# A change to a kernel

A Trainium2 kernel in Tile for eight cores. Each change is traced through the code before it is run; then its result is given, and at the end why.

## The inputs

From the reference program:

~~~python
kernel_name = 'mk_seq_preln_d1_jaxref_r4_a699bd'
~~~

The reference program's inputs, by name, type and shape, before any split over the cores:

~~~text
L0_attn_x: bfloat16 [8, 1024, 256]
L0_attn_w_qkva: bfloat16 [768, 256]
L0_attn_gamma: bfloat16 [256]
L0_ffn_router_w: bfloat16 [256, 8]
L0_ffn_w0_kernel: bfloat16 [8, 256, 1368]
L0_ffn_w1_kernel: bfloat16 [8, 256, 1368]
L0_ffn_wo_kernel: bfloat16 [8, 1368, 256]
~~~

## The kernel

This version passes the check below. Parts that the changes do not touch are left out, as marked.

~~~python
from contextlib import ExitStack
import concourse.bass as bass
import concourse.tile as tile
from concourse import mybir
from concourse.libnrt import (
    PhysicalAddress,
    get_dma_mask_from_physical,
    logical_to_physical_core_id,
)
F32 = mybir.dt.float32
F16 = mybir.dt.float16
BF16 = mybir.dt.bfloat16
# ... lines 13 to 16 left out
ACTF = mybir.ActivationFunctionType
ET = mybir.EngineType
X = mybir.AxisListType.X
T = 1024
D = 256
H = 1368
E = 8
C = 256
KT = T // 128
HC = 11
LN_EPS = 1e-5
# ... lines 28 to 31 left out
def kernel(tc, ins, outs):
    nc = tc.nc
    x_d = ins["L0_attn_x"]
    wq_d = ins["L0_attn_w_qkva"]
    gm_d = ins["L0_attn_gamma"]
    rw_d = ins["L0_ffn_router_w"]
    w0_d = ins["L0_ffn_w0_kernel"]
    w1_d = ins["L0_ffn_w1_kernel"]
    wo_d = ins["L0_ffn_wo_kernel"]
    out = outs[0]
    with (
# ... lines 43 to 48 stand in the diff
        xr = x_d[0].rearrange("(k p) d -> p k d", p=128)
        for q in range(4):
            eng = nc.sync if q % 2 == 0 else nc.scalar
            eng.dma_start(out=xs[:, 2 * q : 2 * q + 2, :], in_=xr[:, 2 * q : 2 * q + 2, :])
        wq = bp.tile([128, 6, D], BF16, name="wq")
        nc.sync.dma_start(out=wq[:], in_=wq_d[:, :].rearrange("(c p) d -> p c d", p=128))
        gm = cp.tile([128, 2], F32, name="gm")
        nc.gpsimd.dma_start(out=gm[:], in_=gm_d[:].rearrange("(p j) -> p j", j=2))
        rwb = cp.tile([128, 2, E], BF16, name="rwb")
        nc.scalar.dma_start(out=rwb[:], in_=rw_d[:, :].rearrange("(p j) e -> p j e", j=2))
        w0s, w1s, wos = [], [], []
        def load_expert(e):
            w0 = wp.tile([128, 2, H], BF16, name="w0")
            w1 = wp.tile([128, 2, H], BF16, name="w1")
            wo = wp.tile([128, HC, D], BF16, name="wo")
# ... lines 64 to 70 left out
            w0s.append(w0)
            w1s.append(w1)
            wos.append(wo)
        xn = bp.tile([128, T, 2], BF16, name="xn")
        x1td = bp.tile([128, KT, D], F32, name="x1td")
        accd = tc.dram_tile([T + 256, D], F32, name="accd")
        mv = cp.tile([128, KT, 2], F32, name="mv")
        mv2 = cp.tile([128, KT, 2], F32, name="mv2")
        rstd = cp.tile([128, KT], F32, name="rstd")
        lg = cp.tile([128, KT, E], F32, name="lg")
        oh = cp.tile([128, 2, KT, E], BF16, name="oh")
        mx = cp.tile([128, KT, 8], F32, name="mx")
        ix = cp.tile([128, KT, 8], U32, name="ix")
        ec = cp.tile([128, 2, KT], F32, name="ec")
# ... lines 85 to 95 stand in the diff
            one = cp.tile([128, 1], F32, name="one")
            nc.vector.memset(one[:], 1.0)
            dummy = cp.tile([128, 4], F32, name="dummy")
            nc.scalar.activation(dummy[:, 0:1], one[:], ACTF.Sigmoid)
            mhalf = cp.tile([128, KT], F32, name="mhalf")
            nc.vector.memset(mhalf[:], -0.5)
            ones256 = cp.tile([128, 128], BF16, name="ones256")
            nc.vector.memset(ones256[:], 1.0 / D)
            onesb = cp.tile([128, 128], BF16, name="onesb")
            nc.vector.memset(onesb[:], 1.0)
# ... lines 106 to 108 left out
            idb = ib[:, 0, 0:128]
            nc.gpsimd.memset(idb, 0.0)
            nc.gpsimd.affine_select(
                out=idb, in_=idb, compare_op=ALU.not_equal, fill=1.0, base=0,
                pattern=[[-1, 128]], channel_multiplier=1,
# ... lines 114 to 116 left out
            nc.vector.tensor_copy(idf, idb)
            trif = cp.tile([128, 128], F32, name="trif")
            nc.gpsimd.memset(trif[:], 1.0)
            nc.gpsimd.affine_select(
                out=trif[:], in_=trif[:], compare_op=ALU.is_gt, fill=0.0, base=0,
                pattern=[[1, 128]], channel_multiplier=-1,
            )
            io8 = cp.tile([128, E], F32, name="io8")
            nc.gpsimd.iota(io8[:], pattern=[[1, E]], base=0, channel_multiplier=0, allow_small_or_imprecise_dtypes=True)
            tok2 = cp.tile([128, 2 * KT], F16, name="tok2")
            nc.gpsimd.iota(tok2[:], pattern=[[0, 2], [128, KT]], base=0, channel_multiplier=1, allow_small_or_imprecise_dtypes=True)
            dum = cp.tile([128, 24], F32, name="dum")
            nc.gpsimd.iota(dum[:], pattern=[[0, 8], [128, 3]], base=T, channel_multiplier=1, allow_small_or_imprecise_dtypes=True)
            def warm_up(n, tag):
                pw_ = pp.tile([128, 512], F32, name="pwarm", tag=tag, bufs=4)
                for i in range(n):
                    nc.tensor.matmul(pw_[:], lhsT=warm[:, 0:128], rhs=warm[:], start=True, stop=True)
            warm_up(8, "att")
            h = ap_.tile([128, KT, D], F32, name="h")
# ... lines 136 to 138 left out
            def stats1(k):
                st = cp.tile([128, 6], F32, name=f"st{k}")
                nc.vector.bn_stats(out=st[:], in_=xs[:, k, :])
                return lambda: nc.vector.bn_aggr(out=mv[:, k, :], in_=st[:])
            def scale1(f):
                ks = slice(f * 4, f * 4 + 4)
                nc.vector.tensor_scalar(vfl[:, ks], mv[:, ks, 1], LN_EPS, 1e-24 / D, ALU.add, ALU.mult)
                nc.vector.tensor_tensor(vfl[:, ks], vfl[:, ks], mv[:, ks, 1], ALU.max)
                nc.gpsimd.tensor_tensor(r1[:, ks], vfl[:, ks], mhalf[:, 0:4], ALU.pow)
            def norm1(f):
                ks = slice(f * 4, f * 4 + 4)
# ... lines 150 to 152 left out
                if f == 0:
                    nc.gpsimd.tensor_scalar(
                        h[:, 3, :], xs[:, 3, :], mv[:, 3, 0:1], r1[:, 3:4], ALU.subtract, ALU.mult
                    )
                for k in range(f * 4, f * 4 + on_dve):
                    nc.vector.tensor_scalar(
                        h[:, k, :], xs[:, k, :], mv[:, k, 0:1], r1[:, k : k + 1], ALU.subtract, ALU.mult
                    )
                for k in range(f * 4 + 2, f * 4 + 4) if f == 1 else ():
                    nc.scalar.activation(
                        h[:, k, :], xs[:, k, :], ACTF.Identity, bias=nmr[:, k : k + 1], scale=r1[:, k : k + 1]
                    )
            hhi = ap_.tile([128, 2, T], BF16, name="hhi")
            hlo = ap_.tile([128, 2, T], BF16, name="hlo")
            def turn(f, j):
                ph = pp.tile([128, 512], F32, name="ph", tag="tp", bufs=4)
                for kk in range(4):
                    nc.tensor.transpose(ph[:, kk * 128 : (kk + 1) * 128], h[:, f * 4 + kk, j::2], idf)
                return ph
            def split(f, j, ph):
                sl = slice(f * 512, (f + 1) * 512)
                nc.scalar.activation(hhi[:, j, sl], ph[:], ACTF.Copy, scale=gm[:, j : j + 1])
                nc.vector.scalar_tensor_tensor(
                    hlo[:, j, sl], ph[:], gm[:, j : j + 1], hhi[:, j, sl], ALU.mult, ALU.subtract
# ... lines 177 to 182 left out
            wT = ap_.tile([128, 2, 3 * D], BF16, name="wT")
            for j in range(2):
                pw = pp.tile([128, 3 * D], BF16, name="pw", tag="tp", bufs=4)
                for c in range(6):
                    nc.tensor.transpose(pw[:, c * 128 : (c + 1) * 128], wq[:, c, j::2], idb)
                nc.scalar.copy(wT[:, j, :], pw[:])
            warm_up(4, "att")
            norm1(0)
            aggs.append(stats1(7))
# ... lines 192 to 197 left out
            load_expert(0)
            trib = cp.tile([128, 128], BF16, name="trib")
            nc.gpsimd.tensor_copy(trib[:], trif[:])
            io16 = cp.tile([128, 136], F16, name="io16")
            nc.gpsimd.iota(io16[:], pattern=[[16, 136]], base=0, channel_multiplier=0, allow_small_or_imprecise_dtypes=True)
            io128 = cp.tile([128, 24], F16, name="io128")
            nc.gpsimd.iota(io128[:], pattern=[[128, 24]], base=0, channel_multiplier=0, allow_small_or_imprecise_dtypes=True)
            nio = cp.tile([128, 128], F16, name="nio")
            nc.gpsimd.iota(nio[:], pattern=[[-1, 128]], base=0, channel_multiplier=0, allow_small_or_imprecise_dtypes=True)
# ... lines 207 to 212 stand in the diff
                load_expert(e)
            norm1(1)
            def proj(f, s, jj):
                sl = slice(f * 512, (f + 1) * 512)
                ps = pp.tile([128, 512], F32, name="pj", tag="att", bufs=4)
                n = 0
                for src in (hhi, hlo):
                    for j in range(2):
                        nc.tensor.matmul(
                            ps[:], lhsT=wT[:, j, s * D + jj : (s + 1) * D : 2], rhs=src[:, j, sl],
# ... lines 223 to 225 left out
                return ps
            def gate_(pa):
                a = ap2.tile([128, 512], F32, name="a")
                nc.scalar.activation(a[:], pa[:], ACTF.Sigmoid)
                return a
            ys = [[None, None], [None, None]]
            def scan(f, jj, a, pkv):
                y = ap2.tile([128, 512], F32, name=f"y{jj}")
                nc.vector.tensor_tensor_scan(
                    y[:], a[:], pkv[:], 0.0 if f == 0 else ys[0][jj][:, 511:512], ALU.mult, ALU.add
# ... lines 236 to 238 left out
            def outp(f, jj, pq):
                nc.vector.tensor_tensor(qys[f][:, jj, :], ys[f][jj][:], pq[:], ALU.mult)
            xT = ap_.tile([128, 2, T], BF16, name="xT")
            def turn_x(f):
                px = pp.tile([128, 2, 512], BF16, name="px", tag="tp", bufs=4)
                for kk in range(4):
                    for j in range(2):
                        nc.tensor.transpose(px[:, j, kk * 128 : (kk + 1) * 128], xs[:, f * 4 + kk, j::2], idb)
                nc.scalar.copy(xT[:, :, f * 512 : (f + 1) * 512], px[:])
            pa0, k0 = [pp.tile([128, 512], F32, name="pj", tag="att", bufs=4) for _ in range(2)]
            for n, (src, j) in enumerate(((hhi, 0), (hhi, 1), (hlo, 0), (hlo, 1))):
                for ps, sx in ((pa0, 2), (k0, 1)):
                    nc.tensor.matmul(
                        ps[:], lhsT=wT[:, j, sx * D : (sx + 1) * D : 2], rhs=src[:, j, 0:512], start=(n == 0), stop=(n == 3),
# ... lines 253 to 269 left out
            prw = pp.tile([128, E], F32, name="prw", tag="tp", bufs=4)
            for j in range(2):
                nc.tensor.matmul(prw[:], lhsT=ones256[:], rhs=rwb[:, j, :], start=(j == 0), stop=(j == 1))
            rwc = cp.tile([128, 2, E], F32, name="rwc")
            nc.vector.tensor_tensor(rwc[:], rwb[:], prw[:].unsqueeze(1).to_broadcast([128, 2, E]), ALU.subtract)
            rwh = cp.tile([128, 2, E], BF16, name="rwh")
            nc.vector.tensor_copy(rwh[:], rwc[:])
            rwl = cp.tile([128, 2, E], BF16, name="rwl")
            nc.vector.tensor_tensor(rwl[:], rwc[:], rwh[:], ALU.subtract)
# ... lines 279 to 285 left out
            def x_part(k):
                pt = pp.tile([128, 272], F32, name="pt", tag="tp", bufs=4)
                ts = slice(k * 128, (k + 1) * 128)
                for j in range(2):
                    nc.tensor.matmul(
                        pt[:, j * 128 : j * 128 + 136], lhsT=xT[:, j, ts], rhs=ib[:, j, :], start=(j == 0), stop=False, skip_group_check=True
                    )
                for j in range(2):
                    nc.tensor.matmul(
                        pt[:, 128:136], lhsT=xT[:, j, ts], rhs=rwl[:, j, :], start=False, stop=False, skip_group_check=True
                    )
                return pt
            def y_part(k, j, pt):
                f, kk = divmod(k, 4)
                nc.tensor.matmul(
                    pt[:, j * 128 : j * 128 + 136], lhsT=qys[f][:, j, kk * 128 : (kk + 1) * 128], rhs=iff[:, j, :],
                    start=False, stop=(j == 1), skip_group_check=True,
                )
            sums = cp.tile([128, 2, KT], F32, name="sums")
            nmean = cp.tile([128, KT], F32, name="nmean")
            def keep_x1(k, pt):
                nc.scalar.activation(
                    x1td[:, k, :].rearrange("t (p j) -> t j p", j=2),
                    pt[:, 0:272].rearrange("t (j b) -> t j b", j=2)[:, :, 0:128],
                    ACTF.Copy, accum_out=sums[:, 0, k : k + 1],
# ... lines 311 to 325 stand in the diff
                nc.vector.tensor_copy(ec[:, :, ks], ix[:, ks, 0:2].rearrange("p k c -> p c k"))
                nc.vector.tensor_tensor(
                    oh[:, :, ks, :],
                    ec[:, :, ks].unsqueeze(3).to_broadcast([128, 2, 4, E]),
                    io8[:].unsqueeze(1).unsqueeze(1).to_broadcast([128, 2, 4, E]),
                    ALU.is_equal,
                )
            def count(f):
                ks = slice(f * 4, f * 4 + 4)
                if f == 0:
                    nc.tensor.matmul(
                        pc[:].rearrange("p c k e -> p (c k e)"), lhsT=seven[:], rhs=onesb[:], start=True, stop=False, skip_group_check=True
                    )
                nc.tensor.matmul(pc[:, :, ks, :], lhsT=trib[:], rhs=oh[:, :, ks, :], start=False, stop=False, skip_group_check=True)
                for dk in range(1, 4):
                    nc.tensor.matmul(
                        pc[:, :, f * 4 + dk : f * 4 + 4, :], lhsT=onesb[:], rhs=oh[:, :, f * 4 : f * 4 + 4 - dk, :],
                        start=False, stop=(f == 1 and dk == 3), skip_group_check=True,
                    )
                if f == 0:
                    for k in range(4):
                        nc.tensor.matmul(
                            pc[:, :, 4:8, :], lhsT=onesb[:],
                            rhs=oh[:, :, k : k + 1, :].to_broadcast([128, 2, 4, E]),
                            start=False, stop=False, skip_group_check=True,
# ... lines 351 to 383 stand in the diff
                y_part(k, 0, pt)
# ... lines 385 to 397 stand in the diff
            outp(1, 1, pq1)
            count(0)
            pn = pp.tile([128, E], F32, name="pn", tag="att", bufs=4)
            for k in range(4):
                nc.tensor.matmul(pn[:], lhsT=onesb[:], rhs=oh[:, 0, k, :], start=(k == 0), stop=False)
            pts = [x_part(k) for k in range(4, 8)]
# ... lines 404 to 428 stand in the diff
            nc.vector.tensor_tensor(pos[:, 0], pc[:, 0], oh[:, 0], ALU.mult)
            nc.vector.tensor_tensor(
# ... lines 431 to 508 stand in the diff
                    oh1[:, sl, :], nio[:].unsqueeze(1).to_broadcast([128, 2, 128]),
                    l128[:, sl].unsqueeze(2).to_broadcast([128, 2, 128]), ALU.is_equal,
                )
            def slot_cols(half, c):
                sl = slice(8 * half, 8 * half + 8)
                if c == 2:
                    nc.vector.tensor_tensor(
                        o24[:, sl, 2, :], io128[:].unsqueeze(1).to_broadcast([128, 8, 24]),
                        h128[:, sl].unsqueeze(2).to_broadcast([128, 8, 24]), ALU.is_equal,
                    )
                else:
                    val = (tok2[:], gf)[c]
# ... lines 521 to 568 stand in the diff
                        start=(c == 0), stop=(c == HC - 1),
                    )
# ... lines 571 to 592 stand in the diff
            def cmb(e, hf, k):
                nc.tensor.matmul(
# ... lines 595 to 652 stand in the diff
                base = arm.logical - rank
                phys = lambda r: logical_to_physical_core_id(base + r, arm.node_id_4, trn_type="TRN2")
                if rank == 0:
                    def own(eng, a, b):
                        eng.dma_start(
                            out=out[0, a * 128 : b * 128, :].rearrange("(u p) d -> p u d", p=128), in_=mine[:, a:b, :]
                        )
                    own(nc.sync, 0, 2)
                    own(nc.scalar, 2, 4)
                    inc = sum(bin(get_dma_mask_from_physical(phys(r), phys(0))).count("1") for r in range(1, 8))
                    cc.wait_entry_barrier(synchronizes=[every[:]])
                    for k in range(KT):
                        cc.wait_inc(cc.sems[k], inc, acquire=[every[:, k]])
                        eng = nc.sync if k % 2 == 0 else nc.scalar
                        eng.dma_start(
# ... lines 668 to 672 left out
                else:
                    pa = PhysicalAddress.from_phys(phys(0), node_id=arm.node_id_4)
                    for k in range(KT):
                        cc.remote_dma(
                            every[:, k, rank, :], mine[:, k, :], remote_sem=cc.sems[k], pid=pa.pnc, routing_id=pa.rid,
                            dma_engine_mask=get_dma_mask_from_physical(phys(rank), phys(0)),
                        )
~~~

## The check

Each version is built for the chip and then run in the instruction-level simulator with its race detector on. The run must end, and the outputs must be finite and agree with the reference within bounds. A version can fail by a data race, a semaphore race, a deadlock, NaN or inf, wrong values, a read of memory that it has not written, or a refusal by the build. The simulator fills memory that was never written with NaN and refuses most reads of bytes that still belong to an earlier tile. Tile gives a tile its slot at its first write; tiles of one tag take their slots in the order in which the code first writes them, while other ready work may be reordered; a deadlock over slots is found when the kernel is built.

## Change 1, to the kernel above

~~~diff
--- before.py
+++ after.py
@@ -43,6 +43,7 @@
         tc.sbuf_pool(name="const", bufs=1) as cp,
         tc.sbuf_pool(name="wts", bufs=5) as wp,
         tc.sbuf_pool(name="big", bufs=1) as bp,
+        tc.psum_pool(name="ps", bufs=1) as pp,
         ExitStack() as ctx,
     ):
         xs = bp.tile([128, KT, D], BF16, name="xs")
@@ -85,11 +86,11 @@
         idx = cp.tile([128, E, 16], U16, name="idx")
         tg = cp.tile([128, 3, 24], F32, name="tg")
         sidx = cp.tile([128, 24], U32, name="sidx")
+        region = ExitStack()
+        region.enter_context(tc.manual_schedule(engines={ET.PE, ET.Activation, ET.DVE, ET.Pool}))
         with (
             tc.sbuf_pool(name="att", bufs=1) as ap_,
             tc.sbuf_pool(name="att2", bufs=2) as ap2,
-            tc.psum_pool(name="pa", bufs=1) as pp,
-            tc.manual_schedule(engines={ET.PE, ET.Activation, ET.DVE, ET.Pool}),
         ):
             warm = cp.tile([128, 512], BF16, name="warm")
             nc.vector.memset(warm[:], 0.0)
@@ -207,6 +208,9 @@
             nc.gpsimd.tensor_scalar(nio[:], nio[:], 7.5, None, ALU.add)
             zero = cp.tile([128, D], F32, name="zero")
             nc.gpsimd.memset(zero[:], 0.0)
+            sio = cp.tile([128, C], F16, name="sio")
+            nc.gpsimd.iota(sio[:], pattern=[[1, C]], base=0, channel_multiplier=0, allow_small_or_imprecise_dtypes=True)
+            nc.gpsimd.tensor_scalar(sio[:], sio[:], -7.5, None, ALU.add)
             io1k = cp.tile([128, T], F16, name="io1k")
             nc.gpsimd.iota(io1k[:], pattern=[[1, T]], base=0, channel_multiplier=0, allow_small_or_imprecise_dtypes=True)
             for e in range(1, E):
@@ -311,15 +315,10 @@
                 )
                 nc.gpsimd.tensor_scalar(nmean[:, k : k + 1], sums[:, 0, k : k + 1], -1.0 / D, None, ALU.mult)
             def spread(k):
-                junk = ap2.tile([128, D], BF16, name="junk")
+                junk = cp.tile([128, D], BF16, name="junk", bufs=2)
                 nc.scalar.activation(
                     junk[:], x1td[:, k, :], ACTF.Square, bias=nmean[:, k : k + 1], accum_out=sums[:, 1, k : k + 1]
                 )
-            def top2(k, pt):
-                nc.vector.max(out=mx[:, k, :], in_=pt[:, 128:136])
-                def index():
-                    nc.vector.max_index(out=ix[:, k, :], in_max=mx[:, k, :], in_values=pt[:, 128:136])
-                return index
             pc = pp.tile([128, 2, KT, E], F32, name="pc", tag="att", bufs=4)
             def choose(f):
                 ks = slice(f * 4, f * 4 + 4)
@@ -351,33 +350,31 @@
                         )
             var = cp.tile([128, KT], F32, name="var")
             nm2 = cp.tile([128, KT], F32, name="nm2")
-            def scale2(f):
-                ks = slice(f * 4, f * 4 + 4)
-                nc.gpsimd.tensor_scalar(var[:, ks], sums[:, 1, ks], 1.0 / D, LN_EPS, ALU.mult, ALU.add)
-                nc.gpsimd.tensor_tensor(rstd[:, ks], var[:, ks], mhalf[:, 0:4], ALU.pow)
-                nc.gpsimd.tensor_tensor(nm2[:, ks], nmean[:, ks], rstd[:, ks], ALU.mult)
-            def norm2(f, engines):
-                xnt = ap2.tile([128, 4, D], BF16, name="xnt")
-                pxn = pp.tile([128, 2, 512], BF16, name="pxn", tag="tp", bufs=4)
-                for kk in range(4):
-                    k = f * 4 + kk
-                    eng = engines[kk]
-                    if eng is nc.scalar:
-                        nc.scalar.activation(
-                            xnt[:, kk, :], x1td[:, k, :], ACTF.Identity, bias=nm2[:, k : k + 1], scale=rstd[:, k : k + 1]
-                        )
-                    else:
-                        eng.tensor_scalar(
-                            xnt[:, kk, :], x1td[:, k, :], rstd[:, k : k + 1], nm2[:, k : k + 1], ALU.mult, ALU.add
-                        )
+            xnt = cp.tile([128, KT, D], BF16, name="xnt")
+            def norm2(k, eng):
+                if eng is nc.scalar:
+                    nc.scalar.activation(
+                        xnt[:, k, :], x1td[:, k, :], ACTF.Identity, bias=nm2[:, k : k + 1], scale=rstd[:, k : k + 1]
+                    )
+                else:
+                    eng.tensor_scalar(
+                        xnt[:, k, :], x1td[:, k, :], rstd[:, k : k + 1], nm2[:, k : k + 1], ALU.mult, ALU.add
+                    )
+            def turn_xn(f):
+                pxn = pp.tile([128, 2, 512], BF16, name="pxn", tag="att", bufs=4)
                 for kk in range(4):
                     for j in range(2):
-                        nc.tensor.transpose(pxn[:, j, kk * 128 : (kk + 1) * 128], xnt[:, kk, j::2], idb)
+                        nc.tensor.transpose(pxn[:, j, kk * 128 : (kk + 1) * 128], xnt[:, f * 4 + kk, j::2], idb)
                 return pxn
             def keep_xn(f, pxn, a, b):
                 nc.scalar.copy(
                     xn[:, f * 512 + a : f * 512 + b, :].rearrange("p t j -> p j t"), pxn[:, :, a:b]
                 )
+            def top2(ks, pts):
+                for i, k in enumerate(ks):
+                    nc.vector.max(out=mx[:, k, :], in_=pts[i][:, 128:136])
+                for i, k in enumerate(ks):
+                    nc.vector.max_index(out=ix[:, k, :], in_max=mx[:, k, :], in_values=pts[i][:, 128:136])
             pts = []
             for k in range(4):
                 pt = x_part(k)
@@ -385,13 +382,15 @@
                 y_part(k, 1, pt)
                 pts.append(pt)
             pq0 = proj(1, 0, 0)
+            top2(range(4), pts)
             for k in range(4):
-                top2(k, pts[k])()
                 nc.vector.tensor_copy(lg[:, k, :], pts[k][:, 128:136])
                 keep_x1(k, pts[k])
             for k in range(4):
                 spread(k)
-            scale2(0)
+            nc.gpsimd.tensor_scalar(var[:, 0:4], sums[:, 1, 0:4], 1.0 / D, LN_EPS, ALU.mult, ALU.add)
+            nc.gpsimd.tensor_tensor(rstd[:, 0:4], var[:, 0:4], mhalf[:, 0:4], ALU.pow)
+            nc.gpsimd.tensor_tensor(nm2[:, 0:4], nmean[:, 0:4], rstd[:, 0:4], ALU.mult)
             choose(0)
             outp(1, 0, pq0)
             pq1 = proj(1, 0, 1)
@@ -404,25 +403,27 @@
             for j in range(2):
                 for k in range(4, 8):
                     y_part(k, j, pts[k - 4])
-            pxn0 = norm2(0, [nc.vector] * 4)
+            for k in range(4):
+                norm2(k, nc.vector)
             for k in range(4, 8):
-                g = top2(k, pts[k - 4])
-                g()
-                nc.vector.tensor_copy(lg[:, k, :], pts[k - 4][:, 128:136])
-            keep_x1(4, pts[0])
-            keep_x1(5, pts[1])
+                keep_x1(k, pts[k - 4])
             spread(4)
-            keep_x1(6, pts[2])
             spread(5)
-            keep_x1(7, pts[3])
-            spread(6)
-            spread(7)
-            scale2(1)
-            keep_xn(0, pxn0, 0, 512)
+            top2(range(4, 8), pts)
             choose(1)
+            warm_up(2, "tp")
+            pxn0 = turn_xn(0)
             for k in range(4, 8):
                 nc.tensor.matmul(pn[:], lhsT=onesb[:], rhs=oh[:, 0, k, :], start=False, stop=(k == KT - 1))
             count(1)
+            for k in (6, 7):
+                st2 = cp.tile([128, 6], F32, name=f"st2_{k}")
+                nc.vector.bn_stats(out=st2[:], in_=x1td[:, k, :])
+                nc.vector.bn_aggr(out=mv2[:, k, :], in_=st2[:])
+            nc.gpsimd.tensor_scalar(var[:, 4:6], sums[:, 1, 4:6], 1.0 / D, LN_EPS, ALU.mult, ALU.add)
+            nc.gpsimd.tensor_scalar(var[:, 6:8], mv2[:, 6:8, 1], LN_EPS, None, ALU.add)
+            nc.gpsimd.tensor_tensor(rstd[:, 4:8], var[:, 4:8], mhalf[:, 0:4], ALU.pow)
+            nc.gpsimd.tensor_tensor(nm2[:, 4:8], nmean[:, 4:8], rstd[:, 4:8], ALU.mult)
             cnt = cp.tile([128, E], F32, name="cnt")
             nc.vector.tensor_scalar(cnt[:], pn[:], float(C), None, ALU.min)
             pos = cp.tile([128, 2, KT, E], F32, name="pos")
@@ -431,78 +432,111 @@
                 pos[:, 1], pc[:, 1], cnt[:].unsqueeze(1).to_broadcast([128, KT, E]), ALU.add
             )
             nc.vector.tensor_tensor(pos[:, 1], pos[:, 1], oh[:, 1], ALU.mult)
-            pcs = cp.tile([128, 2 * KT], F32, name="pcs")
-            nc.vector.tensor_reduce(
-                out=pcs[:], in_=pos[:].rearrange("p c k e -> p (c k) e"), axis=X, op=ALU.add
-            )
-            pxn1 = norm2(1, [nc.scalar] * 3 + [nc.gpsimd])
-            keep_xn(1, pxn1, 0, 256)
-            keep_xn(1, pxn1, 256, 512)
+            v0 = cp.tile([128, KT], F32, name="v0")
+            nc.vector.tensor_tensor(v0[:], pos[:, 0, :, 0], pos[:, 1, :, 0], ALU.add)
+            pick = cp.tile([128, KT, C], BF16, name="pick")
+            def picks(k):
+                nc.vector.tensor_scalar(pick[:, k, :], sio[:], v0[:, k : k + 1], None, ALU.is_equal)
+            psx = [pp.tile([128, C], F32, name=f"psx{j}", tag="tp", bufs=4) for j in range(2)]
+            def sel(k, j):
+                nc.tensor.matmul(
+                    psx[j][:], lhsT=xnt[:, k, j::2], rhs=pick[:, k, :], start=(k == 0), stop=(k == KT - 1)
+                )
+            warm_up(2, "tp")
+            for k in range(4):
+                picks(k)
+                sel(k, 0)
+                sel(k, 1)
+            nc.scalar.activation(dummy[:, 2:3], one[:], ACTF.Exp)
+            keep_xn(0, pxn0, 0, 256)
+            keep_xn(0, pxn0, 256, 512)
+            norm2(4, nc.scalar)
+            norm2(5, nc.scalar)
+            norm2(6, nc.gpsimd)
+            norm2(7, nc.vector)
+            for k in range(4, 8):
+                picks(k)
+            for j in range(2):
+                for k in range(4, 8):
+                    sel(k, j)
+            for k in range(4, 8):
+                nc.vector.tensor_copy(lg[:, k, :], pts[k - 4][:, 128:136])
+            x0 = cp.tile([128, 2, C], BF16, name="x0")
+            for j in range(2):
+                nc.vector.tensor_copy(x0[:, j, :], psx[j][:])
+            ex = cp.tile([128, KT, E], F32, name="ex")
+            nc.gpsimd.tensor_tensor(ex[:], lg[:], mx[:, :, 0:1].to_broadcast([128, KT, E]), ALU.subtract)
+            d12 = cp.tile([128, KT], F32, name="d12")
+            nc.gpsimd.tensor_tensor(d12[:], mx[:, :, 1], mx[:, :, 0], ALU.subtract)
+            nc.gpsimd.tensor_tensor(d12[:], d12[:], rstd[:], ALU.mult)
+            nc.gpsimd.tensor_tensor(ex[:], ex[:], rstd[:].unsqueeze(2).to_broadcast([128, KT, E]), ALU.mult)
+            nc.scalar.activation(d12[:], d12[:], ACTF.Exp)
+            nc.scalar.activation(ex[:], ex[:], ACTF.Exp)
+            nc.scalar.activation(dummy[:, 1:2], ex[:, 0, 0:1], ACTF.Gelu_apprx_tanh)
             B16 = 1.5 * 2 ** 27
-            t16 = cp.tile([128, 2 * KT], F32, name="t16")
-            nc.vector.tensor_scalar(t16[:], pcs[:], float(C) - 7.5, B16, ALU.min, ALU.add)
-            pcl = cp.tile([128, 2 * KT], F32, name="pcl")
-            nc.vector.tensor_scalar(pcl[:], pcs[:], float(C) - 7.5, None, ALU.min)
+            B128 = 1.5 * 2 ** 30
+            NT = 2 * KT
+            pcs = cp.tile([128, NT], F32, name="pcs")
+            pcl = cp.tile([128, NT], F32, name="pcl")
+            t16 = cp.tile([128, NT], F32, name="t16")
+            ec272 = cp.tile([128, NT], F32, name="ec272")
+            m16 = cp.tile([128, NT], F16, name="m16")
+            l16 = cp.tile([128, NT], F16, name="l16")
+            ol = cp.tile([128, NT, 16], F16, name="ol")
+            olr = cp.tile([128, NT, 8, 16], F16, name="olr")
+            t128 = cp.tile([128, NT], F32, name="t128")
+            ec3 = cp.tile([128, NT], F32, name="ec3")
+            h128 = cp.tile([128, NT], F16, name="h128")
+            l128 = cp.tile([128, NT], F16, name="l128")
+            es = cp.tile([128, KT], F32, name="es")
+            gate = cp.tile([128, 2, KT], F32, name="gate")
+            o24 = cp.tile([128, NT, 3, 24], F16, name="o24")
+            oh1 = cp.tile([128, NT, 128], F16, name="oh1")
+            gf = gate[:].rearrange("p c k -> p (c k)")
             ecf = ec[:].rearrange("p c k -> p (c k)")
-            ec272 = cp.tile([128, 2 * KT], F32, name="ec272")
-            nc.vector.tensor_scalar(ec272[:], ecf, 272.0, None, ALU.mult)
-            m16 = cp.tile([128, 2 * KT], F16, name="m16")
-            nc.vector.scalar_tensor_tensor(m16[:], t16[:], -B16, ec272[:], ALU.add, ALU.add)
-            l16 = cp.tile([128, 2 * KT], F16, name="l16")
-            nc.vector.scalar_tensor_tensor(l16[:], t16[:], -B16, pcl[:], ALU.add, ALU.subtract)
             def cmp_one_hot(out_ap, iota_ap, val, n):
                 nc.vector.tensor_tensor(
-                    out_ap, iota_ap.unsqueeze(1).to_broadcast([128, 2 * KT, n]),
-                    val[:].unsqueeze(2).to_broadcast([128, 2 * KT, n]), ALU.is_equal,
-                )
-            def times(out_ap, in_ap, val, n):
+                    out_ap, iota_ap.unsqueeze(1).to_broadcast([128, NT, n]),
+                    val[:].unsqueeze(2).to_broadcast([128, NT, n]), ALU.is_equal,
+                )
+            def small1():
+                nc.vector.tensor_reduce(
+                    out=pcs[:], in_=pos[:].rearrange("p c k e -> p (c k) e"), axis=X, op=ALU.add
+                )
+                nc.vector.tensor_scalar(ec272[:], ecf, 272.0, None, ALU.mult)
+                nc.vector.tensor_scalar(t16[:], pcs[:], float(C) - 7.5, B16, ALU.min, ALU.add)
+                nc.vector.tensor_scalar(pcl[:], pcs[:], float(C) - 7.5, None, ALU.min)
+                nc.vector.tensor_scalar(ec3[:], ecf, 384.0, None, ALU.mult)
+                nc.vector.tensor_scalar(t128[:], pcl[:], -56.0, B128, ALU.add, ALU.add)
+                nc.vector.scalar_tensor_tensor(l16[:], t16[:], -B16, pcl[:], ALU.add, ALU.subtract)
+                nc.vector.scalar_tensor_tensor(m16[:], t16[:], -B16, ec272[:], ALU.add, ALU.add)
+            def table1():
+                cmp_one_hot(ol[:], nio[:, 0:16], l16, 16)
+            oms = {}
+            def table2(e, n):
+                oms[e] = cp.tile([128, NT, 17 * n], F16, name=f"om{e}")
+                cmp_one_hot(oms[e][:], io16[:, 17 * e : 17 * (e + n)], m16, 17 * n)
+            def table3():
                 nc.vector.tensor_tensor(
-                    out_ap, in_ap, val.unsqueeze(2).to_broadcast([128, 2 * KT, n]), ALU.mult
-                )
-            ol = cp.tile([128, 2 * KT, 16], F16, name="ol")
-            cmp_one_hot(ol[:], nio[:, 0:16], l16, 16)
-            om0 = cp.tile([128, 2 * KT, 34], F16, name="om0")
-            cmp_one_hot(om0[:], io16[:, 0:34], m16, 34)
-            times(ol[:], ol[:], tok2[:], 16)
-            olr = cp.tile([128, 2 * KT, 8, 16], F16, name="olr")
-            nc.vector.tensor_copy(olr[:], ol[:].unsqueeze(2).to_broadcast([128, 2 * KT, 8, 16]))
-            pidx = pp.tile([128, 34], F32, name="pidx", tag="att", bufs=4)
-            for i in range(2 * KT):
-                nc.tensor.matmul(
-                    pidx[:], lhsT=olr[:, i].rearrange("p a b -> p (a b)"), rhs=om0[:, i, :], start=(i == 0), stop=(i == 2 * KT - 1)
-                )
-            B128 = 1.5 * 2 ** 30
-            t128 = cp.tile([128, 2 * KT], F32, name="t128")
-            nc.vector.tensor_scalar(t128[:], pcl[:], -56.0, B128, ALU.add, ALU.add)
-            ec3 = cp.tile([128, 2 * KT], F32, name="ec3")
-            nc.vector.tensor_scalar(ec3[:], ecf, 384.0, None, ALU.mult)
-            nc.vector.tensor_scalar(
-                idx[:, 0:2, :], pidx[:].rearrange("p (e c) -> p e c", c=17)[:, :, 0:16], 2.0, None, ALU.mult
-            )
-            warm_up(10, "att")
-            om1 = cp.tile([128, 2 * KT, 102], F16, name="om1")
-            cmp_one_hot(om1[:], io16[:, 34:136], m16, 102)
-            ex = cp.tile([128, KT, E], F32, name="ex")
-            nc.vector.tensor_tensor(ex[:], lg[:], mx[:, :, 0:1].to_broadcast([128, KT, E]), ALU.subtract)
-            nc.vector.tensor_tensor(ex[:], ex[:], rstd[:].unsqueeze(2).to_broadcast([128, KT, E]), ALU.mult)
-            nc.scalar.activation(ex[:], ex[:], ACTF.Exp)
-            d12 = cp.tile([128, KT], F32, name="d12")
-            nc.vector.tensor_tensor(d12[:], mx[:, :, 1], mx[:, :, 0], ALU.subtract)
-            nc.vector.tensor_tensor(d12[:], d12[:], rstd[:], ALU.mult)
-            nc.scalar.activation(d12[:], d12[:], ACTF.Exp)
-            nc.scalar.activation(dummy[:, 1:2], d12[:, 0:1], ACTF.Gelu_apprx_tanh)
-            h128 = cp.tile([128, 2 * KT], F16, name="h128")
-            nc.vector.scalar_tensor_tensor(h128[:], t128[:], -B128, ec3[:], ALU.add, ALU.add)
-            l128 = cp.tile([128, 2 * KT], F16, name="l128")
-            nc.vector.scalar_tensor_tensor(l128[:], t128[:], -B128, pcl[:], ALU.add, ALU.subtract)
-            es = cp.tile([128, KT], F32, name="es")
-            nc.vector.tensor_reduce(out=es[:], in_=ex[:], axis=X, op=ALU.add)
-            gate = cp.tile([128, 2, KT], F32, name="gate")
-            nc.vector.reciprocal(gate[:, 0, :], es[:])
-            nc.vector.tensor_tensor(gate[:, 1, :], d12[:], gate[:, 0, :], ALU.mult)
-            o24 = cp.tile([128, 2 * KT, 3, 24], F16, name="o24")
-            oh1 = cp.tile([128, 2 * KT, 128], F16, name="oh1")
-            gf = gate[:].rearrange("p c k -> p (c k)")
+                    ol[:], ol[:], tok2[:].unsqueeze(2).to_broadcast([128, NT, 16]), ALU.mult
+                )
+            def table4():
+                nc.vector.tensor_copy(olr[:], ol[:].unsqueeze(2).to_broadcast([128, NT, 8, 16]))
+            def table5(e, n):
+                pidx = pp.tile([128, 17 * n], F32, name="pidx", tag="tp", bufs=4)
+                for i in range(NT):
+                    nc.tensor.matmul(
+                        pidx[:], lhsT=olr[:, i].rearrange("p a b -> p (a b)"), rhs=oms[e][:, i, :], start=(i == 0), stop=(i == NT - 1)
+                    )
+                nc.vector.tensor_scalar(
+                    idx[:, e : e + n, :], pidx[:].rearrange("p (e c) -> p e c", c=17)[:, :, 0:16], 2.0, None, ALU.mult
+                )
+            def small2():
+                nc.vector.tensor_reduce(out=es[:], in_=ex[:], axis=X, op=ALU.add)
+                nc.vector.scalar_tensor_tensor(h128[:], t128[:], -B128, ec3[:], ALU.add, ALU.add)
+                nc.vector.scalar_tensor_tensor(l128[:], t128[:], -B128, pcl[:], ALU.add, ALU.subtract)
+                nc.vector.reciprocal(gate[:, 0, :], es[:])
+                nc.vector.tensor_tensor(gate[:, 1, :], d12[:], gate[:, 0, :], ALU.mult)
             def token_rows(i):
                 sl = slice(2 * i, 2 * i + 2)
                 nc.vector.tensor_tensor(
@@ -521,48 +555,68 @@
                     nc.vector.tensor_tensor(
                         o24[:, sl, c, :], o24[:, sl, 2, :], val[:, sl].unsqueeze(2).to_broadcast([128, 8, 24]), ALU.mult
                     )
-            for i in range(3):
-                token_rows(i)
-            later = [lambda i=i: token_rows(i) for i in range(3, 8)]
-            later += [lambda f=f, c=c: slot_cols(f, c) for c in (2, 0, 1) for f in range(2)]
-            nc.scalar.dma_start(out=accd[0:T, :].rearrange("(k p) d -> p k d", p=128), in_=x1td[:])
-            nc.scalar.dma_start(out=accd[T : T + 256, :].rearrange("(u p) d -> p u d", u=2), in_=zero[:].unsqueeze(1).to_broadcast([128, 2, D]))
+            def slot_table():
+                ptg = pp.tile([128, 3, 24], F32, name="ptg", tag="tp", bufs=4)
+                for i in range(NT):
+                    nc.tensor.matmul(ptg[:], lhsT=oh1[:, i], rhs=o24[:, i], start=(i == 0), stop=(i == NT - 1))
+                nc.vector.tensor_copy(tg[:], ptg[:])
+                tmp = cp.tile([128, 24], F32, name="tmp")
+                nc.vector.scalar_tensor_tensor(tmp[:], tg[:, 2], -1.0, dum[:], ALU.add, ALU.mult)
+                nc.vector.tensor_tensor(sidx[:], tg[:, 0], tmp[:], ALU.subtract)
+            small1()
+            table1()
         bp2 = ctx.enter_context(tc.sbuf_pool(name="big2", bufs=1))
         every = bp2.tile([128, KT, 8, D], BF16, name="every")
         mine = bp2.tile([128, KT, D], BF16, name="mine")
-        with (
-            tc.sbuf_pool(name="moe", bufs=2) as mp,
-            tc.psum_pool(name="pm", bufs=1) as pp,
-        ):
-            NS = 7
-            xgs = {}
-            def gather(e):
+        with tc.sbuf_pool(name="moe", bufs=2) as mp:
+            NS = E - 1
+            xgs = {0: [x0[:, j, :] for j in range(2)]}
+            def gather(e, used):
                 xg = mp.tile([128, 512, 2], BF16, name="xg", bufs=2)
                 nc.gpsimd.indirect_copy(xg[:], xn[:], idx[:, e : e + 2, :].rearrange("p e c -> p (e c)"), True)
-                for u in range(2):
-                    xgs[e + u] = xg[:, u * C : (u + 1) * C, :]
-            gather(0)
-            hids, eos_, combs = {}, {}, {}
-            eot = {}
+                for ee in used:
+                    xgs[ee] = [xg[:, (ee - e) * C : (ee - e + 1) * C, j] for j in range(2)]
+            hids, eos_, combs, eot = {}, {}, {}, {}
+            last = []
             def w01(e, c):
                 n = chunk_rows(c)
                 if c == 0:
                     hids[e] = mp.tile([128, HC, C], BF16, name="hid")
-                ab = pp.tile([128, 2, C], F32, name="ab", tag="ab", bufs=4)
-                for w, wt in enumerate((w0s[e], w1s[e])):
-                    for j in range(2):
-                        nc.tensor.matmul(
-                            ab[0:n, w, :], lhsT=wt[:, j, c * 128 : c * 128 + n], rhs=xgs[e][:, :, j],
-                            start=(w == 0 and j == 0), stop=(j == 1), skip_group_check=True,
-                        )
+                ab = pp.tile([128, 2, C], F32, name="ab", tag="att", bufs=4)
+                order = [(j, w) for j in range(2) for w in range(2)] if e == 0 else [(j, w) for w in range(2) for j in range(2)]
+                for i, (j, w) in enumerate(order):
+                    nc.tensor.matmul(
+                        ab[0:n, w, :], lhsT=(w0s, w1s)[w][e][:, j, c * 128 : c * 128 + n], rhs=xgs[e][j],
+                        start=(i == 0), stop=(j == 1), skip_group_check=True,
+                    )
                 g = mp.tile([128, C], BF16, name="g", bufs=3)
                 nc.scalar.activation(g[0:n], ab[0:n, 0, :], ACTF.Gelu_apprx_tanh)
                 nc.vector.tensor_tensor(hids[e][0:n, c, :], g[0:n], ab[0:n, 1, :], ALU.mult)
+            def scatter(e):
+                new = []
+                for hf in range(2):
+                    col = 3 * e + hf
+                    sc = nc.gpsimd.indirect_dma_start(
+                        out=accd[:, :], out_offset=bass.IndirectOffsetOnAxis(ap=sidx[:, col : col + 1], axis=0),
+                        in_=eos_[e][:, hf, :], in_offset=None, compute_op=ALU.add,
+                    )
+                    new.append(sc)
+                tc.declare_no_dep(
+                    new[1].ins, new[0].ins, reason="slots of one expert are distinct tokens, empty ones distinct spare rows"
+                )
+                after(new[0], last)
+                last[:] = new
+            def after(ins, earlier):
+                for p in earlier:
+                    tc.add_manual_dep(
+                        ins.ins, p.ins.name, mybir.DependencyInfo(mybir.DependencyClass.Sync, mybir.DependencyReason.DATA),
+                        reason="sums in memory",
+                    )
             def wo_(e, c):
                 n = chunk_rows(c)
                 if c == 0:
-                    eot[e] = [pp.tile([128, D], F32, name="eo", tag="eo", bufs=4) for _ in range(2)]
-                    eos_[e] = mp.tile([128, 2, D], F32 if e < NS else BF16, name="eos" if e < NS else "eosb")
+                    eot[e] = [pp.tile([128, D], F32, name="eo", tag="tp", bufs=4) for _ in range(2)]
+                    eos_[e] = mp.tile([128, 2, D], F32 if e < NS else BF16, name="eos" if e < NS else "eosb", bufs=2 if e < NS else 1)
                 for hf in range(2):
                     nc.tensor.matmul(
                         eot[e][hf][:], lhsT=hids[e][0:n, c, hf * 128 : (hf + 1) * 128], rhs=wos[e][0:n, c, :],
@@ -571,22 +625,21 @@
                 if c == HC - 1:
                     for hf in range(2):
                         col = 3 * e + hf
-                        if e == E - 1 and hf == 1:
+                        if e == 0:
+                            nc.scalar.copy(eos_[e][:, hf, :], eot[e][hf][:])
+                        elif e == E - 1 and hf == 1:
                             nc.vector.tensor_scalar(eos_[e][:, hf, :], eot[e][hf][:], tg[:, 1, col : col + 1], None, ALU.mult)
                         else:
                             nc.scalar.activation(eos_[e][:, hf, :], eot[e][hf][:], ACTF.Copy, scale=tg[:, 1, col : col + 1])
-                        if e < NS:
-                            sc = nc.gpsimd.indirect_dma_start(
-                                out=accd[:, :], out_offset=bass.IndirectOffsetOnAxis(ap=sidx[:, col : col + 1], axis=0),
-                                in_=eos_[e][:, hf, :], in_offset=None, compute_op=ALU.add,
-                            )
-                            if hf == 0:
-                                first = sc
-                            else:
-                                tc.declare_no_dep(sc.ins, first.ins, reason="slots of one expert are distinct tokens, empty ones distinct spare rows")
+                    if 0 < e < NS:
+                        scatter(e)
+            def first_scatter():
+                for hf in range(2):
+                    nc.gpsimd.tensor_scalar(eos_[0][:, hf, :], eos_[0][:, hf, :], tg[:, 1, hf : hf + 1], None, ALU.mult)
+                scatter(0)
             def make_comb(e, u):
                 if u == 0:
-                    combs[e] = mp.tile([128, 2, T], BF16, name="comb")
+                    combs[e] = mp.tile([128, 2, T], BF16, name="comb", bufs=1)
                 nc.vector.tensor_scalar(
                     combs[e][:, u, :], io1k[:], tg[:, 0, 3 * e + u : 3 * e + u + 1], None, ALU.is_equal
                 )
@@ -595,58 +648,57 @@
                     acc[k // 2][:, k % 2, :], lhsT=combs[e][:, hf, k * 128 : (k + 1) * 128], rhs=eos_[e][:, hf, :],
                     start=(hf == 0 and k % 2 == 0), stop=(hf == 1), skip_group_check=True,
                 )
-            LAG = 3
-            with tc.manual_schedule(engines={ET.PE, ET.DVE}):
-                for g in range(E * HC + LAG):
-                    e, c = divmod(g, HC)
-                    if e < E:
-                        w01(e, c)
-                    if g >= LAG:
-                        wo_(*divmod(g - LAG, HC))
-                    if e == 0 and c == 3:
-                        pidx1 = pp.tile([128, 102], F32, name="pidx1", tag="eo", bufs=4)
-                        for i in range(2 * KT):
-                            nc.tensor.matmul(
-                                pidx1[:], lhsT=olr[:, i].rearrange("p a b -> p (a b)"), rhs=om1[:, i, :],
-                                start=(i == 0), stop=(i == 2 * KT - 1),
-                            )
-                        nc.vector.tensor_scalar(
-                            idx[:, 2:8, :], pidx1[:].rearrange("p (e c) -> p e c", c=17)[:, :, 0:16], 2.0, None, ALU.mult
-                        )
-                        gather(2)
-                    if later:
-                        later.pop(0)()
-                        if not later:
-                            ptg = pp.tile([128, 3, 24], F32, name="ptg", tag="eo", bufs=4)
-                            for i in range(2 * KT):
-                                nc.tensor.matmul(ptg[:], lhsT=oh1[:, i], rhs=o24[:, i], start=(i == 0), stop=(i == 2 * KT - 1))
-                            nc.vector.tensor_copy(tg[:], ptg[:])
-                            tmp = cp.tile([128, 24], F32, name="tmp")
-                            nc.vector.scalar_tensor_tensor(tmp[:], tg[:, 2], -1.0, dum[:], ALU.add, ALU.mult)
-                            nc.vector.tensor_tensor(sidx[:], tg[:, 0], tmp[:], ALU.subtract)
-                    if e in (1, 3) and c == 5:
-                        gather(e + 3)
-                    if e == 5 and c in (4, 7):
-                        make_comb(E - 1, c // 7)
-                acc = [pp.tile([128, 2, D], F32, name=f"acc{i}", tag="ab", bufs=4) for i in range(4)]
-                for k in range(4):
-                    cmb(E - 1, 0, k)
-                for k in range(4):
-                    cmb(E - 1, 1, k)
-                for k in range(4, KT):
-                    for hf in range(2):
-                        cmb(E - 1, hf, k)
+            def xn_rest():
+                pxn1 = turn_xn(1)
+                keep_xn(1, pxn1, 0, 256)
+                keep_xn(1, pxn1, 256, 512)
+                nc.scalar.dma_start(out=accd[0:T, :].rearrange("(k p) d -> p k d", p=128), in_=x1td[:])
+                nc.scalar.dma_start(
+                    out=accd[T : T + 256, :].rearrange("(u p) d -> p u d", u=2), in_=zero[:].unsqueeze(1).to_broadcast([128, 2, D])
+                )
+            jobs = {0: [lambda: table2(1, 2)], 1: [table3, xn_rest], 2: [table4], 3: [lambda: table5(1, 2), lambda: gather(1, (1, 2))]}
+            step = 4
+            for job in (
+                [small2]
+                + [lambda i=i: token_rows(i) for i in range(8)]
+                + [lambda f=f, c=c: slot_cols(f, c) for c in (2, 0, 1) for f in range(2)]
+                + [slot_table, first_scatter]
+                + [lambda: table2(3, 2), lambda: table5(3, 2), lambda: gather(3, (3, 4))]
+                + [lambda: table2(5, 3), lambda: table5(5, 3)]
+            ):
+                jobs[step] = [job]
+                step += 1
+            jobs[3 * HC + 4] = [lambda: gather(5, (5,))]
+            jobs[5 * HC + 4] = [lambda: gather(6, (6, 7))]
+            jobs[6 * HC + 4] = [lambda: make_comb(E - 1, 0)]
+            jobs[6 * HC + 7] = [lambda: make_comb(E - 1, 1)]
+            nwo = 0
+            for g in range(E * HC + 3):
+                e, c = divmod(g, HC)
+                if e < E:
+                    w01(e, c)
+                while nwo <= g - (6 if e == 0 else 3):
+                    wo_(*divmod(nwo, HC))
+                    nwo += 1
+                for job in jobs.get(g, ()):
+                    job()
+            acc = [pp.tile([128, 2, D], F32, name=f"acc{i}", tag="att", bufs=4) for i in range(4)]
+            for k in range(KT):
+                for hf in range(2):
+                    cmb(E - 1, hf, k)
             back = bp2.tile([128, 4, 2 * D], F32, name="back")
             for i in range(4):
-                nc.sync.dma_start(
+                ld = nc.sync.dma_start(
                     out=back[:, i, :].rearrange("p (u d) -> p u d", u=2),
                     in_=accd[i * 256 : i * 256 + 256, :].rearrange("(u p) d -> p u d", p=128),
                 )
+                after(ld, last)
             for i in range(4):
                 for u in range(2):
                     nc.vector.tensor_tensor(
                         mine[:, 2 * i + u, :], acc[i][:, u, :], back[:, i, u * D : (u + 1) * D], ALU.add
                     )
+        region.close()
         with tc.collective(replica_groups=[list(range(8))], shared_outs=[every[:]], sems=KT) as cc:
             for arm in tc.SwitchCoreId([ET.Pool, ET.SP, ET.Activation], n=256):
                 rank = arm.logical % 8
~~~

### Trace

1. The diff, hunk by hunk.
 - Pools: one PSUM pool `pp` ("ps") replaces "pa" and "pm". Tags "att" and "tp", both `bufs=4`, serve the whole kernel. `manual_schedule` over PE, Activation, DVE and Pool is now entered through `region` and closed before the collective.
 - Constants: `sio` [128, 256] F16 is added.
 - `junk` moves to `cp`. `top2` becomes one batch of `max` followed by one batch of `max_index`.
 - `xnt` becomes [128, 8, 256] BF16 in `cp`. `norm2` is per token block, and `turn_xn` uses tag "att".
 - First half: `top2(range(4), pts)`, then the `lg` copies and `keep_x1`.
 - Second half: the `lg` copies for blocks 4 to 7 leave their place. `warm_up(2, "tp")` and `turn_xn(0)` enter, and the variance of blocks 6 and 7 comes from `bn_stats`.
 - Selection of expert 0: `v0`, `pick`, `psx` (two tiles of tag "tp"), a second `warm_up(2, "tp")`, `x0`. The later `lg` copies now stand here.
 - Tables become functions, most of them run from `jobs`.
 - Expert loop: `ab` and `acc` use "att"; `eo`, `pidx` and `ptg` use "tp"; scatters are chained by `after`.

2. PSUM space. Two tags times four buffers gives 8 slots. The largest tiles, `ab` [128, 2, 256] F32 and `pw_` [128, 512] F32, are 2048 bytes each, one bank. The Trainium skill gives 8 banks of 2 KiB per partition, so the pool fits exactly. No tag has a fifth slot to fall back on.

3. SBUF growth per partition: `xnt` 4096, `pick` 4096, `x0` 1024, `sio` 512, `junk` 2 × 512 bytes. The three `om` tiles hold 34 + 34 + 51 = 119 columns, against 34 + 102 = 136 before. The old `xnt` and `junk` leave `att2`, and `comb` drops to one buffer. The full total cannot be formed, and the growth is small.

4. Legality of expert 0's selection. `sel` multiplies BF16 `xnt[:, k, j::2]` (128 columns) by BF16 `pick` (256 columns) into F32 [128, 256]: partitions and shape agree. `pick` compares `sio` = slot − 7.5 with `v0`. A token that did not choose expert 0 has `v0` = 0, which no half-integer `sio` equals. This closes as a legal and sensible operand set. The Pool operations added here read `sums`, `mv2`, `lg`, `mx` and `x1td`, all in SBUF; none touches PSUM.

5. "tp" tiles around the second token half. `pts = [x_part(k) for k in range(4, 8)]` runs four trips. Each allocates `pt` with `tag="tp", bufs=4` and writes it with its first matmul. The earlier four `pts` (blocks 0 to 3) have their last readers above this point: `top2(range(4), pts)`, the `lg` copies and `keep_x1`. So blocks 4, 5, 6 and 7 come to hold all four "tp" slots. They are filled by `x_part` and finished by `y_part(k, j, pts[k - 4])`.

6. Which readers must finish before one of those slots is free? For block 4 they are:
 - `keep_x1(4, pts[0])` on Activation;
 - `nc.vector.max` and `max_index` from `top2(range(4, 8), pts)` on DVE;
 - `nc.vector.tensor_copy(lg[:, k, :], pts[k - 4][:, 128:136])` on DVE, now far below.
 A tile's release depends on all its accessors, so the `lg` copy is included.

7. The next "tp" first write in code order after the four `pts` is `warm_up(2, "tp")`, right after `choose(1)`. It allocates `pw_` under "tp" and writes it on PE. Question: must that PE matmul wait for a `lg` copy? Yes. It is the fifth "tp" tile, so it needs a slot from blocks 4 to 7, and every one of those tiles has its `lg` copy still to come.

8. Can DVE reach that `lg` copy while PE stands at the warm-up? The DVE order from the code:
 - `norm2(0..3)`, then `max` and `max_index` for 4 to 7;
 - `choose(1)`;
 - `bn_stats`/`bn_aggr` for 6 and 7;
 - `cnt` from `nc.vector.tensor_scalar(cnt[:], pn[:], float(C), None, ALU.min)`;
 - `pos` from `pc`, then `v0`, `picks(0..3)`, `norm2(7)`, `picks(4..7)`;
 - the `lg` copies.
 `cnt` reads `pn`. The last matmuls of `pn` are `start=False, stop=(k == KT - 1)` for k = 4 to 7, written after `warm_up(2, "tp")` and `turn_xn(0)`. They also read `oh`, which `choose(1)` makes. `pos` likewise needs `count(1)`, later still on PE.

9. The cycle in full. PE `warm_up` waits for a "tp" slot. The slot waits for a DVE `lg` copy. That copy stands behind `cnt` on DVE. `cnt` waits for the `pn` matmuls of k = 4 to 7. Those stand behind `warm_up` on PE. Each link is a printed line.

10. Could the scheduler escape by hoisting the `lg` copies, which need no PE work past `y_part`? PE and DVE are both named in `manual_schedule(engines={ET.PE, ET.Activation, ET.DVE, ET.Pool})`, entered before this code and closed only after the expert loop. The code's order is therefore taken as each engine's order; the definition of that call is not printed, and this is the one assumption. Hoisting the PE work around the warm-up would need the same freedom on PE.

11. Does a PE write that precedes, in code, the readers it waits for always lock? No. The old version had `pxn0 = norm2(0, ...)` take a "tp" slot before the `top2` and `lg` copies of blocks 4 to 7. There those DVE lines followed only `norm2` and needed only `y_part`, already ahead on PE. PE merely stalled until DVE and Activation drained one tile. The difference now is that `cnt`, `pos` and `picks` stand between.

12. The same fault would strike again just below. `psx` takes two "tp" slots and the second `warm_up(2, "tp")` one more, while the `lg` copies follow `picks(4..7)` on DVE. These need no separate count, since the first warm-up is met earlier.

13. Remaining places, briefly. "att": `pn`, `pc` and `pxn0` are three live tiles there. `proj`'s `pq0` and `pq1` end with `outp`, so `pxn0` does not depend on later DVE work for a slot. `jobs`: `small2` is at g = 4, `token_rows` at 5 to 12, `slot_cols` at 13 to 18, `slot_table` at 19, `first_scatter` at 20. Expert 0's last `wo_` falls at g = 16, so `eos_[0]` exists by then. In "tp", `eo` of expert 0 (6 to 16) and expert 1 (14 to 24) leave room for `ptg` at 19.

14. Gathers: `gather(1)` at g = 3 serves expert 1 at g = 11. `gather(3)` at 23 serves g = 33. `gather(5)` at 37 reuses the slot of experts 1 and 2, whose `w01` ends at g = 32. `gather(6)` at 59 reuses that of 3 and 4, ended at 54. All close by order. The `io16` slices reach 17 × 8 = 136 columns, its full width.

15. Weighing. The slot cycle at the first `warm_up(2, "tp")` is met on every schedule that keeps code order on PE and DVE, and it is met at build time, before any value or race can show. Nothing else found comes earlier. The forecast is a deadlock over the "tp" slots, reported when the kernel is built.

Verdict before the run: it deadlocks (chance of passing: 7 in 100).

### Result

The version deadlocked.

~~~text
concourse.bass_interp.DeadlockException: Deadlock detected!
Tile pwarm_602 (needed by I-603, InstMatmult from kernel.py::134) is waiting for a slot of tag 'tp' of pool 'ps' (bufs=4); all of that tag's slots are held by pt_548, pt_553, pt_558, pt_563.
Tile w0_309 (needed by I-312, InstDMACopy from kernel.py::68) is waiting for a slot of tag 'w0' (without tag= or offset=, a tile's tag is its name) of pool 'wts' (bufs=5); all of that tag's slots are held by w0_256, w0_281, w0_288, w0_295, w0_302.
Tile w1_310 (needed by I-313, InstDMACopy from kernel.py::69) is waiting for a slot of tag 'w1' (without tag= or offset=, a tile's tag is its name) of pool 'wts' (bufs=5); all of that tag's slots are held by w1_257, w1_282, w1_289, w1_296, w1_303.
Tile wo_311 (needed by I-314, InstDMACopy from kernel.py::70) is waiting for a slot of tag 'wo' (without tag= or offset=, a tile's tag is its name) of pool 'wts' (bufs=5); all of that tag's slots are held by wo_258, wo_283, wo_290, wo_297, wo_304.
If the tiles on a line above must be live at the same time, raise bufs= for their tag or give some of them another tag.
Core 0, ins I-319, InstDMACopy from kernel.py::68 deadlocked waiting for instruction I-312, InstDMACopy from kernel.py::68 to start in instruction I-319
Core 0, ins I-320, InstDMACopy from kernel.py::69 deadlocked waiting for instruction I-313, InstDMACopy from kernel.py::69 to start in instruction I-320
Core 0, ins I-321, InstDMACopy from kernel.py::70 deadlocked waiting for instruction I-314, InstDMACopy from kernel.py::70 to start in instruction I-321
Core 0, ins I-322, InstDMACopy from kernel.py::71 deadlocked waiting for instruction I-314, InstDMACopy from kernel.py::70 to start in instruction I-322
Core 0, ins I-326, InstDMACopy from kernel.py::68 deadlocked waiting for instruction I-319, InstDMACopy from kernel.py::68 to start in instruction I-326
[cut]
~~~

## Trying a fix

Steps 6 to 9 found this fault: pwarm_602 is the first warm_up(2, "tp") tile, and pt_548, pt_553, pt_558 and pt_563 are blocks 4 to 7. The repair must put their lg copies before cnt; that also serves psx and the second warm-up.

~~~diff
--- before.py
+++ after.py
@@ -411,4 +411,6 @@
             spread(5)
             top2(range(4, 8), pts)
+            for k in range(4, 8):
+                nc.vector.tensor_copy(lg[:, k, :], pts[k - 4][:, 128:136])
             choose(1)
             warm_up(2, "tp")
@@ -460,6 +462,4 @@
                 for k in range(4, 8):
                     sel(k, j)
-            for k in range(4, 8):
-                nc.vector.tensor_copy(lg[:, k, :], pts[k - 4][:, 128:136])
             x0 = cp.tile([128, 2, C], BF16, name="x0")
             for j in range(2):
~~~

All readers of the four pt tiles now precede the wait for pn on DVE and need only matmuls already ahead on PE, so the warm-ups and both psx tiles get slots. The move adds no tile and leaves the ex inputs complete before use. What remains is a fault hidden so far, such as the ordering of the chained scatters. No printed line shows that one failing, so a pass is likelier than not. Chance of passing: 80 in 100.

The patched version passed the check.

The pass confirms that the copies' late place closed the cycle; the patched version was not run on a chip. The patch cures the fault for the check, but gives up the late `lg` copies, which now precede `choose(1)` on DVE. "The repair must put their lg copies before cnt" is false: moving the first warm-up behind `count(1)` would also break the cycle, though no run tested it.

## Why change 1 failed

A slot comes free only after every accessor of its tile, and tiles of one tag are first written in code order. The trace states both rules, and `manual_schedule` is taken to keep PE and DVE in code order. Before the change each `lg` copy stood ahead of `cnt` on DVE, so no slot waited for `pn`. The stalled `w0`, `w1` and `wo` loads are likely consequences.

On a chip. The build stops while the instructions are being ordered, so no program exists and nothing reaches a chip.

The trace in hindsight. Steps 6 to 9 decided it.

Step 12 is false in saying that the same fault "would strike again just below". The second `warm_up(2, "tp")`, written before the first `sel`, and then `psx` would wait for the slots of `pts`. But `cnt` and `pos` need only PE work ahead of that warm-up, and `picks` and `norm2(7)` need no `psx`, so DVE would reach the `lg` copies. PE would stall there, not lock.

Step 13 is false in placing expert 0's last `wo_` at g = 16 and its `eo` at 6 to 16. In `g - (6 if e == 0 else 3)` the `e` is that of the current `w01`, so from g = 11 the lag is 3 and the last `wo_` of expert 0 falls at g = 13. Its conclusions about `eos_[0]` and `ptg` still hold.

The runs bear out step 10's assumption only as far as the named tile and the pass after the move agree with code order. Step 3 formed no full total; the patched version, which adds no tile, was built and passed, so the space suffices.

To carry over. When a reader of a pooled tile is moved later under a manual schedule, list the tag's next first writes that need its slot, and check that neither that reader nor an instruction ahead of it on its engine waits, directly or through others, for work queued behind such a write.
